# A change to a kernel

A Trainium2 kernel in Tile. Each change is traced through the code before it is run; then its result is given, and at the end why.

## The kernel

This version passes the check below.

~~~python
from contextlib import ExitStack, nullcontext
import concourse.bass as bass
import concourse.tile as tile
from concourse import mybir
from concourse.masks import make_identity, make_upper_triangular
from concourse._compat import with_exitstack
F32 = mybir.dt.float32
I32 = mybir.dt.int32
AF = mybir.ActivationFunctionType
ALU = mybir.AluOpType
AX = mybir.AxisListType
SP = mybir.EngineType.SP
ORDERED = {SP, mybir.EngineType.PE, mybir.EngineType.DVE, mybir.EngineType.Activation}
P = 128
NG = 64
D = 256
KD = D // P
E = 8
TT = 4
TB = TT * P
NEG_BIG = 9000000000000000.0
LN_EPS = 1e-5
ALPHA = 0.2
SL = 256
ST = SL // P
ROW = [D + 2, D + 4]
META = D
@with_exitstack
def adj_ffn_kernel(
    ctx: ExitStack,
    tc: tile.TileContext,
    x: bass.AP,
    adj: bass.AP,
    gnn_w: list,
    gnn_a: list,
    router: list,
    w1: list,
    b1: list,
    w2: list,
    b2: list,
    bg: bass.AP,
    gbias: bass.AP,
    out: bass.AP,
):
    nc = tc.nc
    N = x.shape[0]
    NT = N // P
    NB = N // TB
    CUT = NB // 2 + 1
    CAP = N + 2 * SL
    SB = 2 * TB // SL
    FIRST = 3
    LAG = 2
    LATE = 2
    SR = SB * LAG
    SF = SR + E - 1
    KS = (2 * LAG + 2) * SB // 2
    HC = [w.shape[2] // P for w in w1]
    O2 = [KD * h * P for h in HC]
    OB2 = [o + h * D for o, h in zip(O2, HC)]
    OB1 = [o + D for o in OB2]
    WC = [o + h for o, h in zip(OB1, HC)]
    const = ctx.enter_context(tc.tile_pool(name="const", bufs=1))
    work = ctx.enter_context(tc.tile_pool(name="work", bufs=3))
    small = ctx.enter_context(tc.tile_pool(name="small", bufs=2))
    slot = ctx.enter_context(tc.tile_pool(name="slot", bufs=2))
    ps_c = ctx.enter_context(tc.tile_pool(name="ps_c", bufs=2, space=bass.MemoryType.PSUM))
    ps_s = ctx.enter_context(tc.tile_pool(name="ps_s", bufs=1, space=bass.MemoryType.PSUM))
    x_t = x.rearrange("(b t p) d -> b p t d", t=TT, p=P)
    adj_t = adj.rearrange("(b t p) j -> b p t j", t=TT, p=P)
    out_t = out.rearrange("(b t p) d -> b p t d", t=TT, p=P)
    def dram(name, shape):
        return nc.dram_tensor(name, shape, F32, kind="Internal").ap()
    lists = [dram(f"lists{l}", (E * CAP + E * SL, ROW[l])) for l in range(2)]
    bcat = [dram(f"bcat{l}", (E, P, D + HC[l])) for l in range(2)]
    mid = dram("mid", (N, D))
    res = [dram(f"res{i}", (2 * N, D)) for i in range(2)]
    mid_t = mid.rearrange("(b t p) d -> b p t d", t=TT, p=P)
    res_t = [r.rearrange("(b t p k) d -> b p t (k d)", t=TT, p=P, k=2) for r in res]
    sums_t = [mid_t, out_t]
    def part(b):
        return int(b >= CUT)
    ident = const.tile([P, P], F32, name="ident")
    make_identity(nc, ident)
    imod = const.tile([P, NG], F32, name="imod")
    nc.gpsimd.tensor_tensor(imod, ident[:, 0:NG], ident[:, NG : 2 * NG], ALU.add)
    same = const.tile([P, P], F32, name="same")
    nc.gpsimd.memset(same, 0.0)
    for g in range(2):
        r = slice(g * NG, (g + 1) * NG)
        nc.gpsimd.memset(same[r, r], 1.0)
    nhalf = const.tile([P, TT], F32, name="nhalf")
    nc.gpsimd.memset(nhalf, -0.5)
    before = const.tile([P, P], F32, name="before")
    make_upper_triangular(nc, before, 1.0, diag=False)
    ones = const.tile([P, P], F32, name="ones")
    nc.gpsimd.memset(ones, 1.0)
    order = const.tile([P, E], F32, name="order")
    eidx = const.tile([P, 2 * E + 1], F32, name="eidx")
    start = const.tile([P, E], F32, name="start")
    upto = const.tile([P, E, E], F32, name="upto")
    nc.gpsimd.memset(upto, 0.0)
    for e in range(E):
        nc.gpsimd.memset(order[:, e : e + 1], float(E - e))
        nc.gpsimd.memset(start[:, e : e + 1], float(e * CAP))
        nc.gpsimd.memset(upto[:, e, 0 : e + 1], 1.0)
    for e in range(2 * E + 1):
        nc.gpsimd.memset(eidx[:, e : e + 1], float(e))
    pad = const.tile([P, ST, ROW[1]], F32, name="pad")
    nc.gpsimd.memset(pad, 0.0)
    nc.gpsimd.memset(pad[:, :, META : META + 1], float(2 * N))
    nc.gpsimd.memset(pad[:, :, META + 1 : META + 2], -1.0)
    pT_bd = [const.tile([P, TT, P], F32, name=f"pT_bd{i}") for i in range(3)]
    for t in pT_bd:
        nc.gpsimd.memset(t, 0.0)
    gw, av = [], []
    def load_gw(l):
        gw.append(const.tile([P, KD, D + 2], F32, name=f"gw{l}"))
        av.append(const.tile([P, KD, 2], F32, name=f"av{l}"))
        nc.sync.dma_start(
            out=gw[l][:, :, 0:D], in_=gnn_w[l].rearrange("(k p) f -> p k f", p=P)
        )
        nc.sync.dma_start(out=av[l], in_=gnn_a[l])
    def make_gw(l):
        wt = work.tile([P, KD, D], F32, tag="xt", name=f"wt{l}", bufs=2)
        for o in range(KD):
            pt = ps_c.tile([P, D], F32, tag="a", name=f"pwt{l}_{o}")
            for k in range(KD):
                nc.tensor.transpose(
                    pt[:, k * P : (k + 1) * P], gw[l][:, k, o * P : (o + 1) * P], ident
                )
            nc.scalar.copy(wt[:, o, :], pt)
        for k in range(KD):
            pa = ps_c.tile([P, 2], F32, tag="a", name=f"pa{l}_{k}")
            for o in range(KD):
                nc.tensor.matmul(
                    pa,
                    lhsT=wt[:, o, k * P : (k + 1) * P],
                    rhs=av[l][:, o, :],
                    start=(o == 0),
                    stop=(o == KD - 1),
                )
            nc.scalar.copy(gw[l][:, k, D : D + 2], pa)
    rw = [const.tile([P, KD, E], F32, name=f"rw{l}") for l in range(2)]
    gb2 = const.tile([P, 2, E], F32, name="gb2")
    def load_router():
        for l in range(2):
            nc.sync.dma_start(out=rw[l], in_=router[l].rearrange("(k p) e -> p k e", p=P))
        nc.sync.dma_start(out=gb2[:, 0, :], in_=bg.partition_broadcast(P))
        nc.sync.dma_start(out=gb2[:, 1, :], in_=gbias.partition_broadcast(P))
    def counted(name, shape, pattern, base, mult):
        ti = work.tile(shape, I32, tag="ee", name=f"{name}_i")
        nc.gpsimd.iota(ti, pattern=pattern, base=base, channel_multiplier=mult)
        t = const.tile(shape, F32, name=name)
        nc.vector.tensor_copy(t, ti)
        return t
    def gather_biases(l):
        tb = work.tile([P, E, D + HC[l]], F32, tag="yb", name=f"tb{l}", bufs=2)
        nc.sync.dma_start(
            out=tb[:, :, 0:D],
            in_=b2[l].rearrange("e d -> (e d)").partition_broadcast(P).rearrange(
                "p (e d) -> p e d", e=E
            ),
        )
        nc.sync.dma_start(out=tb[:, :, D : D + HC[l]], in_=b1[l])
        if l == 0:
            nc.vector.tensor_scalar(tb[:, :, 0:D], tb[:, :, 0:D], -2.0, None, ALU.add)
        return tb
    def put_biases(l, tb):
        nc.sync.dma_start(out=bcat[l].rearrange("e p d -> p e d"), in_=tb)
    def ln_stats(xb, name):
        st = small.tile([P, TT, 6], F32, tag="st", name=f"st_{name}")
        mv = small.tile([P, TT, 2], F32, tag="mv", name=f"mv_{name}", bufs=4)
        for t in range(TT):
            nc.vector.bn_stats(st[:, t, :], xb[:, t, :])
            nc.vector.bn_aggr(mv[:, t, :], st[:, t, :])
        ve = small.tile([P, TT], F32, tag="ve", name=f"ve_{name}")
        nc.vector.tensor_scalar(ve, mv[:, :, 1], LN_EPS, None, ALU.add)
        rs = small.tile([P, TT], F32, tag="rs", name=f"rs_{name}", bufs=4)
        nc.gpsimd.tensor_tensor(rs, ve, nhalf, ALU.pow)
        return mv, rs
    def ln_apply(xb, stats, outs, name):
        mv, rs = stats
        nb = small.tile([P, TT], F32, tag="nb", name=f"nb_{name}", bufs=4)
        nc.vector.scalar_tensor_tensor(nb, mv[:, :, 0], -1.0, rs, ALU.mult, ALU.mult)
        for t in range(TT):
            nc.scalar.activation(
                outs(t), xb[:, t, :], AF.Identity, bias=nb[:, t : t + 1], scale=rs[:, t : t + 1]
            )
        return nb
    def transposed(src, tag, ptag, name, both):
        xt = work.tile([P, KD, TB], F32, tag=tag, name=f"xt_{name}", bufs=2)
        for k in range(KD):
            pt = ps_c.tile([P, TB], F32, tag=ptag, name=f"pt_{name}_{k}")
            for t in range(TT):
                nc.tensor.transpose(
                    pt[:, t * P : (t + 1) * P], src[:, t, k * P : (k + 1) * P], ident
                )
            if k % 2 == 0 and not both:
                nc.vector.tensor_copy(xt[:, k, :], pt)
            else:
                nc.scalar.copy(xt[:, k, :], pt)
        return xt
    def attend(l, b, blk):
        name = f"g{l}_{b}"
        xs, yb, ai = blk["in"]
        for i in range(2):
            for t in range(TT * l * i // 2, TT * l * (i + 1) // 2):
                for k in range(2):
                    nc.vector.scalar_tensor_tensor(
                        xs[:, t, :],
                        yb[:, t, k * D : (k + 1) * D],
                        cs[:, b * TT + t, k : k + 1],
                        xs[:, t, :],
                        ALU.mult,
                        ALU.add,
                    )
            yield
        stats = ln_stats(xs, name)
        m = work.tile([P, TT, NG], F32, tag="cap", name=f"cap_{name}")
        nc.gpsimd.tensor_scalar(m, ai, 0.0, -NEG_BIG, ALU.is_le, ALU.mult)
        yield
        xn = work.tile([P, TT, D], F32, tag="xn", name=f"xn_{name}", bufs=2)
        ln_apply(xs, stats, lambda t: xn[:, t, :], name)
        yield
        xt = transposed(xn, "xt", "a", name, l == 0 and b < FIRST)
        yield
        wh = work.tile([P, TT, D + 2], F32, tag="wh", name=f"wh_{name}")
        for t in range(TT):
            pw = ps_c.tile([P, D + 2], F32, tag="a", name=f"pw_{name}_{t}")
            for k in range(KD):
                nc.tensor.matmul(
                    pw,
                    lhsT=xt[:, k, t * P : (t + 1) * P],
                    rhs=gw[l][:, k, :],
                    start=(k == 0),
                    stop=(k == KD - 1),
                )
            nc.scalar.copy(wh[:, t, :], pw)
        yield
        sm2 = work.tile([P, TT, NG], F32, tag="sm2", name=f"sm2_{name}")
        nc.vector.tensor_tensor(
            sm2,
            imod.unsqueeze(1).to_broadcast([P, TT, NG]),
            wh[:, :, D + 1 : D + 2].to_broadcast([P, TT, NG]),
            ALU.mult,
        )
        yield
        pe = ps_c.tile([P, TT, NG], F32, tag="a", name=f"pe_{name}")
        nc.tensor.matmul(pe, lhsT=same, rhs=sm2, start=True, stop=False)
        nc.tensor.matmul(
            pe,
            lhsT=ident,
            rhs=wh[:, :, D : D + 1].to_broadcast([P, TT, NG]),
            start=False,
            stop=True,
        )
        ee = work.tile([P, TT, NG], F32, tag="ee", name=f"ee_{name}")
        if l == 1:
            nc.scalar.copy(ee, pe)
            nc.vector.scalar_tensor_tensor(ee, ee, ALPHA, ee, ALU.mult, ALU.max)
            nc.vector.tensor_tensor(ee, ee, m, ALU.add)
        else:
            nc.vector.tensor_tensor(ee, pe, m, ALU.add)
        mx = small.tile([P, TT], F32, tag="emx", name=f"emx_{name}")
        nc.vector.tensor_reduce(mx, ee, AX.X, ALU.max, negate=True)
        sm = small.tile([P, TT], F32, tag="esm", name=f"esm_{name}")
        for t in range(TT):
            nc.scalar.activation(
                ee[:, t, :], ee[:, t, :], AF.Exp, bias=mx[:, t : t + 1],
                accum_out=sm[:, t : t + 1],
            )
        yield
        rc = small.tile([P, TT], F32, tag="erc", name=f"erc_{name}")
        nc.vector.reciprocal(rc, sm)
        nc.vector.tensor_tensor(ee, ee, rc.unsqueeze(2).to_broadcast([P, TT, NG]), ALU.mult)
        yield
        pp = ps_c.tile([NG, TT, P], F32, tag="a", name=f"pp_{name}")
        for t in range(TT):
            nc.tensor.transpose(pp[:, t, :], ee[:, t, :], ident)
        pT = pT_bd[(NB * l + b) % 3]
        nc.vector.tensor_copy(pT[0:NG, :, 0:NG], pp[:, :, 0:NG])
        nc.scalar.copy(pT[NG:P, :, NG:P], pp[:, :, NG:P])
        yield
        po, ex = [], []
        for h in range(TT // 2):
            po.append(ps_c.tile([P, 2, D], F32, tag="a", name=f"po_{name}_{h}"))
            for j in range(2):
                nc.tensor.matmul(
                    po[h][:, j, :],
                    lhsT=pT[:, 2 * h + j, :],
                    rhs=wh[:, 2 * h + j, 0:D],
                    start=True,
                    stop=True,
                )
            ex.append(work.tile([P, 2, D], F32, tag="ex", name=f"ex_{name}_{h}"))
            nc.scalar.activation(ex[h], po[h], AF.Exp)
        yield
        xb = work.tile([P, TT, D], F32, tag="xb", name=f"xb_{name}")
        blk["xb"] = xb
        rs = [slice(2 * h, 2 * h + 2) for h in range(TT // 2)]
        for h, r in enumerate(rs):
            nc.vector.scalar_tensor_tensor(xb[:, r, :], po[h], 0.0, xs[:, r, :], ALU.max, ALU.add)
        yield
        for h, r in enumerate(rs):
            nc.vector.scalar_tensor_tensor(
                xb[:, r, :], ex[h], 1.0, xb[:, r, :], ALU.min, ALU.add
            )
    def largest(lg, name):
        mx = small.tile([P, TT], F32, tag="mx", name=f"mx_{name}", bufs=4)
        nc.vector.tensor_reduce(mx, lg, AX.X, ALU.max)
        eq = small.tile([P, TT, E], F32, tag="eq", name=f"eq_{name}")
        nc.vector.tensor_tensor(
            eq, lg, mx.unsqueeze(2).to_broadcast([P, TT, E]), ALU.is_equal
        )
        nc.vector.tensor_tensor(
            eq, eq, order.unsqueeze(1).to_broadcast([P, TT, E]), ALU.mult
        )
        mo = small.tile([P, TT], F32, tag="mo", name=f"mo_{name}", bufs=4)
        nc.vector.tensor_reduce(mo, eq, AX.X, ALU.max)
        oh = small.tile([P, TT, E], F32, tag="oh", name=f"oh_{name}", bufs=4)
        nc.vector.tensor_tensor(
            oh, eq, mo.unsqueeze(2).to_broadcast([P, TT, E]), ALU.is_equal
        )
        return mx, mo, oh
    cs = const.tile([P, NT, 2], F32, name="cs")
    base = [start, start]
    done = [None, None]
    written = [[], []]
    filled = [[], []]
    summed = []
    def unordered(group, ins, keep=()):
        tc.declare_no_dep(
            ins.ins, group=group, keep=[i.ins for i in keep], reason="different rows"
        )
        tc.add_to_no_dep_group(group, ins.ins)
    def route(l, b, blk):
        name = f"r{l}_{b}"
        xb = blk["xb"]
        stats = ln_stats(xb, name)
        yield
        tn = work.tile([P, TT, ROW[1]], F32, tag="tn", name=f"tn_{name}")
        nb = ln_apply(xb, stats, lambda t: tn[:, t, 0:D], name)
        if l == 0:
            rs1 = small.tile([P, TT], F32, tag="rs1", name=f"rs1_{name}")
            nc.vector.tensor_scalar(rs1, stats[1], 1.0, None, ALU.add)
        yield
        tT = transposed(tn, "tT", "r", name, l == 0 and b < FIRST)
        yield
        pl = ps_c.tile([P, TT, E], F32, tag="r", name=f"pl_{name}")
        for t in range(TT):
            for k in range(KD):
                nc.tensor.matmul(
                    pl[:, t, :],
                    lhsT=tT[:, k, t * P : (t + 1) * P],
                    rhs=rw[l][:, k, :],
                    start=(k == 0),
                    stop=(k == KD - 1),
                )
        lg = small.tile([P, TT, E], F32, tag="lg", name=f"lg_{name}")
        if l == 0:
            nc.vector.tensor_copy(lg, pl)
        else:
            nc.vector.tensor_tensor(lg, pl, gb2[:, 0:1, :].to_broadcast([P, TT, E]), ALU.add)
            nc.vector.tensor_tensor(lg, lg, gb2[:, 1:2, :].to_broadcast([P, TT, E]), ALU.add)
        m1, o1, oh1 = largest(lg, f"{name}a")
        if l == 0:
            for t in range(TT):
                nc.scalar.activation(
                    xb[:, t, :], xb[:, t, :], AF.Identity, bias=nb[:, t : t + 1],
                    scale=rs1[:, t : t + 1],
                )
        ins = nc.scalar.dma_start(out=sums_t[l][b], in_=xb)
        if l == 1:
            unordered("sums", ins)
            summed.append(ins)
        yield
        l2 = small.tile([P, TT, E], F32, tag="l2", name=f"l2_{name}")
        nc.vector.scalar_tensor_tensor(l2, oh1, -1e30, lg, ALU.mult, ALU.add)
        m2, o2, oh2 = largest(l2, f"{name}b")
        mm = small.tile([P, TT, E], F32, tag="mm", name=f"mm_{name}")
        nc.vector.tensor_tensor(mm, oh1, oh2, ALU.add)
        q = small.tile([P, TT], F32, tag="q", name=f"q_{name}")
        nc.vector.tensor_tensor(q, m2, m1, ALU.subtract)
        yield
        nc.scalar.activation(q, q, AF.Exp)
        yield
        r = slice(b * TT, (b + 1) * TT)
        c1 = small.tile([P, TT], F32, tag="c1", name=f"c1_{name}")
        nc.vector.tensor_scalar(c1, q, 1.0, None, ALU.add)
        nc.vector.tensor_scalar(
            tn[:, :, META + 1 : META + 2], o1.unsqueeze(2), -1.0, float(E), ALU.mult, ALU.add
        )
        if l == 0:
            nc.vector.tensor_copy(tn[:, :, META : META + 1], token2[:, r].unsqueeze(2))
            w1st, w2nd, less = cs[:, r, 0:1], cs[:, r, 1:2], 0.0
        else:
            nc.vector.tensor_copy(tn[:, :, META : META + 1], token[:, r].unsqueeze(2))
            w1st, w2nd, less = tn[:, :, META + 2 : META + 3], tn[:, :, META + 3 : META + 4], 1.0
        nc.vector.reciprocal(w1st, c1.unsqueeze(2))
        nc.vector.scalar_tensor_tensor(
            w2nd, q.unsqueeze(2), less, w1st, ALU.subtract, ALU.mult
        )
        yield
        pn = ps_c.tile([P, 2, TT * E], F32, tag="r", name=f"pn_{name}")
        mf = mm.rearrange("p t e -> p (t e)")
        nc.tensor.matmul(pn[:, 0, :], lhsT=before, rhs=mf, start=True, stop=True)
        nc.tensor.matmul(pn[:, 1, :], lhsT=ones, rhs=mf, start=True, stop=True)
        at = small.tile([P, TT + 1, E], F32, tag="at", name=f"at_{name}", bufs=3)
        nc.vector.tensor_copy(at[:, 0, :], base[l])
        for t in range(TT):
            nc.vector.tensor_tensor(
                at[:, t + 1, :], at[:, t, :], pn[:, 1, t * E : (t + 1) * E], ALU.add
            )
        base[l] = at[:, TT, :]
        ps = small.tile([P, TT, E], F32, tag="ps", name=f"ps_{name}")
        nc.vector.tensor_tensor(
            ps, pn[:, 0, :].rearrange("p (t e) -> p t e", e=E), at[:, 0:TT, :], ALU.add
        )
        pos = small.tile([P, 2, TT], F32, tag="pos", name=f"pos_{name}")
        for k, oh in enumerate((oh1, oh2)):
            nc.vector.tensor_tensor(oh, oh, ps, ALU.mult)
            nc.vector.tensor_reduce(pos[:, k, :], oh, AX.X, ALU.add)
        ix = small.tile([P, 2, TT], I32, tag="ix", name=f"ix_{name}")
        nc.vector.tensor_copy(ix, pos)
        yield
        wr = []
        for t in range(TT):
            for k in range(2):
                late = l == 1 and b >= NB - LATE
                if late and len(wr) in (2, 5):
                    yield
                with tc.issue_after(slots.last[-1].ins) if late else nullcontext():
                    ins = nc.gpsimd.indirect_dma_start(
                        out=lists[l],
                        out_offset=bass.IndirectOffsetOnAxis(ap=ix[:, k, t : t + 1], axis=0),
                        in_=tn[:, t, 0 : ROW[l]],
                        in_offset=None,
                    )
                unordered(f"lists{l}", ins, keep=filled[l])
                wr.append(ins)
        written[l].append(wr)
        yield
        if b - (CUT if b >= CUT and l == 0 else 0) >= LAG:
            slots.take(l, b, SB, plan(l, f"p{l}_{b}", SB))
        if b == NB - 1 or (l == 0 and b == CUT - 1):
            bi = small.tile([P, E], I32, tag="bi", name=f"bi{l}_{b}")
            nc.vector.tensor_copy(bi, base[l])
            yield
            for e, at in zip(range(0, E, 2), rests(l, f"p{l}_{b}r")):
                fill_up(l, bi, range(e, e + 2))
                yield
            slots.take(l, b, SF, (*at, sum(written[l], [])), True)
    def fill_up(l, bi, es):
        wr = []
        for e in es:
            r = nc.values_load(
                bi[0:1, e : e + 1], engines=[SP], min_val=0, max_val=E * CAP - SL,
                skip_runtime_bounds_check_because="a list ends within its room",
            )
            ins = nc.sync.dma_start(
                out=lists[l][bass.ds(r, SL), :].rearrange("(t p) d -> p t d", p=P),
                in_=pad[:, :, 0 : ROW[l]],
            )
            unordered(f"lists{l}", ins)
            wr.append(ins)
        written[l].append(wr)
        filled[l].extend(wr)
    def waiting(lf, name):
        gt = small.tile([P, E, KS], F32, tag="gt", name=f"gt_{name}")
        nc.vector.tensor_tensor(
            gt,
            lf.unsqueeze(2).to_broadcast([P, E, KS]),
            steps.unsqueeze(1).to_broadcast([P, E, KS]),
            ALU.is_gt,
        )
        ns = small.tile([P, E], F32, tag="ns", name=f"ns_{name}", bufs=3)
        nc.vector.tensor_reduce(ns, gt, AX.X, ALU.add)
        return ns
    def summed_up(out, ns, name):
        cu = small.tile([P, E, E], F32, tag="cu", name=f"cu_{name}")
        nc.vector.tensor_tensor(cu, upto, ns.unsqueeze(1).to_broadcast([P, E, E]), ALU.mult)
        nc.vector.tensor_reduce(out, cu, AX.X, ALU.add)
    def took(l, ns, name):
        du = small.tile([P, E + 1], F32, tag="du", name=f"du2_{name}", bufs=3)
        nc.vector.tensor_copy(du[:, E : E + 1], done[l][:, E : E + 1])
        nc.vector.tensor_tensor(du[:, 0:E], done[l][:, 0:E], ns, ALU.add)
        done[l] = du
    def plan(l, name, n):
        if done[l] is None:
            du = small.tile([P, E + 1], F32, tag="du", name=f"du_{name}", bufs=3)
            nc.vector.tensor_scalar(du, eidx[:, 0 : E + 1], float(CAP // SL), None, ALU.mult)
            done[l] = du
        lf = small.tile([P, E], F32, tag="lf", name=f"lf_{name}")
        nc.vector.scalar_tensor_tensor(lf, done[l][:, 0:E], -float(SL), base[l], ALU.mult, ALU.add)
        nc.vector.tensor_scalar(lf, lf, float(SL - 1), None, ALU.subtract)
        ns = waiting(lf, name)
        cum = small.tile([P, E], F32, tag="cum", name=f"cum_{name}")
        summed_up(cum, ns, name)
        ge = small.tile([P, n, E], F32, tag="ge", name=f"ge_{name}")
        nc.vector.tensor_tensor(
            ge,
            cum.unsqueeze(1).to_broadcast([P, n, E]),
            snum[:, 0:n].unsqueeze(2).to_broadcast([P, n, E]),
            ALU.is_le,
        )
        es = small.tile([P, SF], F32, tag="es", name=f"es_{name}", bufs=5)
        nc.vector.tensor_reduce(es[:, 0:n], ge, AX.X, ALU.add)
        pv = small.tile([P, E], F32, tag="pv", name=f"pv_{name}")
        nc.vector.tensor_tensor(pv, cum, ns, ALU.subtract)
        w = small.tile([P, E], F32, tag="w", name=f"w_{name}")
        nc.vector.tensor_tensor(w, done[l][:, 0:E], pv, ALU.subtract)
        nc.vector.tensor_tensor(
            ge,
            eidx[:, 0:E].unsqueeze(1).to_broadcast([P, n, E]),
            es[:, 0:n].unsqueeze(2).to_broadcast([P, n, E]),
            ALU.is_equal,
        )
        nc.vector.tensor_tensor(ge, ge, w.unsqueeze(1).to_broadcast([P, n, E]), ALU.mult)
        us = small.tile([P, SF], F32, tag="us", name=f"us_{name}")
        nc.vector.tensor_reduce(us[:, 0:n], ge, AX.X, ALU.add)
        tab = small.tile([P, 2, SF], I32, tag="tab", name=f"tab_{name}", bufs=5)
        nc.vector.tensor_tensor(tab[:, 0, 0:n], us[:, 0:n], snum[:, 0:n], ALU.add)
        nc.vector.tensor_scalar(tab[:, 1, 0:n], es[:, 0:n], float(E - 1), None, ALU.min)
        tk = small.tile([P, E], F32, tag="tk", name=f"tk_{name}")
        nc.vector.tensor_scalar(tk, pv, -1.0, float(n), ALU.mult, ALU.add)
        nc.vector.scalar_tensor_tensor(tk, tk, 0.0, ns, ALU.max, ALU.min)
        took(l, tk, name)
        return es, tab, sum(written[l], [])
    def rests(l, name):
        lf = small.tile([P, E], F32, tag="lf", name=f"lf_{name}")
        nc.vector.scalar_tensor_tensor(lf, done[l][:, 0:E], -float(SL), base[l], ALU.mult, ALU.add)
        ns = waiting(lf, name)
        nc.vector.tensor_scalar(lf, lf, float(P), None, ALU.subtract)
        pairs = waiting(lf, f"{name}p")
        cc = small.tile([P, 2 * E], F32, tag="cc", name=f"cc_{name}", bufs=1)
        nc.vector.tensor_scalar(cc[:, 0:E], pairs, 2.0, None, ALU.mult)
        nc.vector.tensor_tensor(cc[:, E : 2 * E], ns, pairs, ALU.subtract)
        yield
        cum = small.tile([P, 2 * E], F32, tag="cum2", name=f"cum_{name}", bufs=1)
        summed_up(cum[:, 0:E], cc[:, 0:E], f"{name}p")
        summed_up(cum[:, E : 2 * E], cc[:, E : 2 * E], name)
        nc.vector.tensor_scalar(
            cum[:, E : 2 * E], cum[:, E : 2 * E], cum[:, E - 1 : E], None, ALU.add
        )
        np_ = small.tile([P, 1], F32, tag="np", name=f"np_{name}", bufs=1)
        nc.vector.tensor_scalar(np_, cum[:, E - 1 : E], 0.5, None, ALU.mult)
        at = small.tile([P, SF], F32, tag="hat", name=f"hat_{name}", bufs=1)
        nc.vector.scalar_tensor_tensor(at, sful, np_, snum, ALU.min, ALU.add)
        yield
        ge = work.tile([P, SF, 2 * E + 1], F32, tag="ee", name=f"ge_{name}")
        nc.vector.tensor_tensor(
            ge[:, :, 0 : 2 * E],
            cum.unsqueeze(1).to_broadcast([P, SF, 2 * E]),
            at.unsqueeze(2).to_broadcast([P, SF, 2 * E]),
            ALU.is_le,
        )
        vs = small.tile([P, SF], F32, tag="vs", name=f"vs_{name}", bufs=1)
        nc.vector.tensor_reduce(vs, ge[:, :, 0 : 2 * E], AX.X, ALU.add)
        yield
        w = small.tile([P, 2 * E + 1], F32, tag="w2", name=f"w_{name}", bufs=1)
        nc.vector.tensor_tensor(w[:, 0 : 2 * E], cc, cum, ALU.subtract)
        for i in range(2):
            wi = w[:, i * E : (i + 1) * E]
            nc.vector.scalar_tensor_tensor(wi, done[l][:, 0:E], 2.0, wi, ALU.mult, ALU.add)
        nc.vector.tensor_tensor(w[:, E : 2 * E], w[:, E : 2 * E], cc[:, 0:E], ALU.add)
        nc.vector.tensor_scalar(
            w[:, 2 * E : 2 * E + 1], done[l][:, E : E + 1], 2.0, -2.0 * SR, ALU.mult, ALU.add
        )
        nc.vector.tensor_tensor(
            ge,
            eidx.unsqueeze(1).to_broadcast([P, SF, 2 * E + 1]),
            vs.unsqueeze(2).to_broadcast([P, SF, 2 * E + 1]),
            ALU.is_equal,
        )
        nc.vector.tensor_tensor(
            ge, ge, w.unsqueeze(1).to_broadcast([P, SF, 2 * E + 1]), ALU.mult
        )
        us = small.tile([P, SF], F32, tag="us", name=f"us_{name}")
        nc.vector.tensor_reduce(us, ge, AX.X, ALU.add)
        tab = small.tile([P, 2, SF], I32, tag="tab", name=f"tab_{name}", bufs=5)
        nc.vector.tensor_tensor(tab[:, 0, :], us, at, ALU.add)
        es = small.tile([P, SF], F32, tag="es", name=f"es_{name}", bufs=5)
        nc.vector.tensor_scalar(es, vs, float(E), -float(E), ALU.is_ge, ALU.mult)
        nc.vector.tensor_tensor(es, es, vs, ALU.add)
        nc.vector.tensor_scalar(tab[:, 1, :], es, float(E - 1), None, ALU.min)
        took(l, ns, name)
        bu = small.tile([P, E], F32, tag="bu", name=f"bu_{name}")
        nc.vector.tensor_scalar(bu, done[l][:, 0:E], float(SL), None, ALU.mult)
        base[l] = bu
        yield es, tab
    def fetch(sl, name):
        l, rows = sl["l"], P if sl["rest"] else SL
        xg = slot.tile([P, ST, ROW[1]], F32, tag="xg", name=f"xg_{name}", bufs=8)
        for s, r in sl["of"]:
            n = (r.stop - r.start) * P
            u = nc.values_load(
                sl["tab"][0:1, 0, s : s + 1], engines=[SP], min_val=0,
                max_val=(E * CAP + E * SL - n) // rows,
                skip_runtime_bounds_check_because="the plan's places are within the lists",
            )
            ins = nc.sync.dma_start(
                out=xg[:, r, 0 : ROW[l]],
                in_=lists[l][bass.ds(u * rows, n), :].rearrange("(t p) d -> p t d", p=P),
            )
            unordered(f"lists{l}", ins, keep=sl["filled"])
        return xg
    class Slots:
        def __init__(self):
            self.all = []
            self.need = []
            self.nf = self.nw = self.nx = self.nh = self.ny = 0
            self.limit = 0
            self.ready = None
            self.last = []
        def take(self, l, b, n, plan, rest=False):
            es, tab, ins = plan
            slots = [[(s, slice(0, ST))] for s in range(SR if rest else n)]
            if rest:
                for i, s in enumerate(range(SR, n, ST)):
                    of = [(s + t, slice(t, t + 1)) for t in range(min(ST, n - s))]
                    k = (ST + 1) * i + ST if l == 0 else 2 * i + 1 if len(of) > 1 else len(slots)
                    slots.insert(k, of)
            for of in slots:
                self.all.append(
                    {"l": l, "of": of, "es": es, "tab": tab, "filled": ins, "wc": [],
                     "part": part(b), "sums": list(summed), "rest": rest,
                     "st": of[-1][1].stop}
                )
                self.need.extend((len(self.all) - 1, s) for s, _ in of)
        def fetch(self):
            self.limit = self.nf
            while self.nf < min(len(self.all), self.ny + 8):
                sl = self.all[self.nf]
                sl["xg"] = fetch(sl, f"s{self.nf}")
                self.nf += 1
        def weights(self):
            k, s = self.need[self.nw]
            sl = self.all[k]
            l = sl["l"]
            e = nc.values_load(
                sl["tab"][0:1, 1, s : s + 1], engines=[SP], min_val=0, max_val=E - 1,
                skip_runtime_bounds_check_because="the plan's experts are below E",
            )
            wc = slot.tile([P, WC[l]], F32, tag="wc", name=f"wc_s{self.nw}", bufs=4)
            self.nw += 1
            nc.sync.dma_start(
                out=wc[:, 0 : O2[l]].rearrange("p (k f) -> p k f", k=KD),
                in_=w1[l][bass.ds(e, 1), :, :].rearrange("o (k p) f -> p (o k) f", p=P),
            )
            nc.sync.dma_start(
                out=wc[:, O2[l] : OB2[l]].rearrange("p (k f) -> p k f", k=HC[l]),
                in_=w2[l][bass.ds(e, 1), :, :].rearrange("o (k p) f -> p (o k) f", p=P),
            )
            nc.sync.dma_start(
                out=wc[:, OB2[l] : WC[l]],
                in_=bcat[l][bass.ds(e, 1), :, :].rearrange("o p f -> (o p) f"),
            )
            sl["wc"].append(wc)
        def ahead(self):
            used = sum(len(sl["of"]) for sl in self.all[: self.ny])
            while self.nw < min(used + 4, len(self.need)):
                self.weights()
        def x(self):
            k = self.nx
            if k == min(self.limit, self.nf) or k > self.nh + 1:
                return
            self.nx += 1
            sl = self.all[k]
            self.ahead()
            xg = sl["xg"]
            px = ps_s.tile([P, KD, SL], F32, bufs=4, tag="hy", name=f"px_s{k}")
            st, rest, whole = sl["st"], sl["rest"], len(sl["of"]) == 1
            for c in range(KD):
                for t in range(st):
                    nc.tensor.transpose(
                        px[:, c, t * P : (t + 1) * P], xg[:, t, c * P : (c + 1) * P], ident
                    )
            xT = slot.tile([P, KD, SL], F32, tag="xT", name=f"xT_s{k}")
            nc.vector.tensor_copy(xT[:, :, 0 : st * P], px[:, :, 0 : st * P])
            sl["xT"] = xT
            to = slot.tile([P, ST], I32, tag="to", name=f"to_s{k}", bufs=8)
            sl["to"] = to[:, 0:st]
            at, first, s = xg[:, 0:st, META], xg[:, 0:st, META + 1], sl["of"][0][0]
            if whole:
                ne, by = first, sl["es"][:, s : s + 1]
            else:
                ne, by = slot.tile([P, ST], F32, tag="ne", name=f"ne_s{k}"), 0.0
                nc.vector.tensor_tensor(ne, first, sl["es"][:, s : s + ST], ALU.not_equal)
            if sl["l"] == 0:
                nc.vector.scalar_tensor_tensor(sl["to"], ne, by, at, ALU.not_equal, ALU.add)
                return
            if rest:
                sl["place"] = place[:, 0:st] if whole else place[:, 0:1].to_broadcast([P, ST])
                free = slot.tile([P, ST], F32, tag="free", name=f"free_s{k}")
                nc.vector.tensor_tensor(free[:, 0:st], at, sl["place"], ALU.subtract)
                le = slot.tile([P, ST, SL], F32, tag="le", name=f"le_s{k}", bufs=1)
                for _, r in sl["of"]:
                    n = (r.stop - r.start) * P
                    for t in range(r.start, r.stop):
                        nc.vector.tensor_scalar(
                            le[:, t, 0:n], places[:, 0:n], free[:, t : t + 1], None, ALU.is_ge
                        )
                sl["le"] = le
            else:
                nc.vector.tensor_copy(sl["to"], at)
            cf = slot.tile([P, ST], F32, tag="cf", name=f"cf_s{k}", bufs=6)
            sl["cf"] = cf
            nc.vector.scalar_tensor_tensor(
                cf[:, 0:st], ne, by, xg[:, 0:st, META + 3], ALU.not_equal, ALU.mult
            )
            nc.vector.tensor_tensor(cf[:, 0:st], cf[:, 0:st], xg[:, 0:st, META + 2], ALU.add)
        def spare(self, k):
            sl = self.all[k]
            st = sl["st"]
            at = sl["xg"][:, 0:st, META]
            le = sl["le"]
            pu = ps_c.tile([P, ST], F32, tag="r", name=f"pu_s{k}")
            for _, r in sl["of"]:
                for u in range(r.start, r.stop):
                    c = (u - r.start) * P
                    for t in range(r.start, r.stop):
                        nc.tensor.matmul(
                            pu[:, u : u + 1],
                            lhsT=le[:, t, c : c + P],
                            rhs=ones[:, 0:1],
                            start=(t == r.start),
                            stop=(t == r.stop - 1),
                        )
            ix = slot.tile([P, ST], F32, tag="ix", name=f"ix_s{k}")
            ix = ix[:, 0:st]
            nc.vector.scalar_tensor_tensor(ix, sl["place"], -2.0 * N, pu[:, 0:st], ALU.add, ALU.add)
            nc.vector.scalar_tensor_tensor(ix, at, 2.0 * N, ix, ALU.is_equal, ALU.mult)
            nc.vector.tensor_tensor(sl["to"], ix, at, ALU.add)
        def h(self):
            k = self.nh
            self.weighted()
            if k == self.nx or k == self.ny + 2:
                return
            self.nh += 1
            sl = self.all[k]
            l = sl["l"]
            wc, xT = sl["wc"], sl["xT"]
            hT = slot.tile([P, HC[l], SL], F32, tag="hT", name=f"hT_s{k}")
            for f in range(0, HC[l], 2):
                ph = ps_s.tile([P, 2, SL], F32, tag="hy", name=f"ph_s{k}_{f}", bufs=4)
                cols = [slice(r.start * P, r.stop * P) for _, r in sl["of"]]
                for j in range(2):
                    for w, r in zip(wc, cols):
                        for c in range(KD):
                            o = c * HC[l] * P + (f + j) * P
                            nc.tensor.matmul(
                                ph[:, j, r],
                                lhsT=w[:, o : o + P],
                                rhs=xT[:, c, r],
                                start=(c == 0),
                                stop=(c == KD - 1),
                            )
                for j in range(2):
                    for w, r in zip(wc, cols):
                        nc.scalar.activation(
                            hT[:, f + j, r], ph[:, j, r], AF.Gelu if l == 0 else AF.Relu,
                            bias=w[:, OB1[l] + f + j : OB1[l] + f + j + 1],
                        )
            sl["hT"] = hT
            if l == 1 and sl["rest"]:
                self.spare(k)
        def y(self):
            k = self.ny
            self.weighted()
            if k == self.nh:
                return
            self.ny += 1
            sl = self.all[k]
            l = sl["l"]
            wc, hT = sl["wc"], sl["hT"]
            py = ps_s.tile([P, ST, D], F32, tag="hy", name=f"py_s{k}", bufs=4)
            ys = slot.tile([P, ST, D], F32, tag="ys", name=f"ys_s{k}", bufs=4)
            for w, (_, r) in zip(wc, sl["of"]):
                for t in range(r.start, r.stop):
                    for f in range(HC[l]):
                        nc.tensor.matmul(
                            py[:, t, :],
                            lhsT=hT[:, f, t * P : (t + 1) * P],
                            rhs=w[:, O2[l] + f * D : O2[l] + (f + 1) * D],
                            start=(f == 0),
                            stop=(f == HC[l] - 1),
                        )
                nc.vector.tensor_tensor(
                    ys[:, r, :],
                    py[:, r, :],
                    w[:, OB2[l] : OB1[l]].unsqueeze(1).to_broadcast([P, r.stop - r.start, D]),
                    ALU.add,
                )
            sl["ys"] = ys
            for t in range(sl["st"]):
                if l == 0:
                    ins = nc.gpsimd.indirect_dma_start(
                        out=res[sl["part"]],
                        out_offset=self.row(sl, t),
                        in_=ys[:, t, :],
                        in_offset=None,
                        bounds_check=2 * N - 1,
                        oob_is_err=False,
                    )
                    unordered(f"res{sl['part']}", ins)
            if l == 1:
                self.ready = k
            self.ahead()
        def row(self, sl, t):
            return bass.IndirectOffsetOnAxis(ap=sl["to"][:, t : t + 1], axis=0)
        def weighted(self):
            k = self.ready
            if k is None:
                return
            self.ready = None
            sl = self.all[k]
            ys, cf = sl["ys"], sl["cf"]
            now = []
            for t in range(sl["st"]):
                nc.scalar.activation(
                    ys[:, t, :], ys[:, t, :], AF.Identity, scale=cf[:, t : t + 1]
                )
                ins = nc.gpsimd.indirect_dma_start(
                    out=out,
                    out_offset=self.row(sl, t),
                    in_=ys[:, t, :],
                    in_offset=None,
                    compute_op=ALU.add,
                )
                both = now if len(sl["of"]) > 1 else []
                unordered("sums", ins, keep=self.last + sl["sums"] + both)
                now.append(ins)
            self.last = now
    def load_block(l, b, first=None):
        tag, bufs = ("yb", 2) if l == 0 and b == FIRST else ("xs", 3)
        xs = work.tile([P, TT, D], F32, tag=tag, name=f"xs{l}_{b}", bufs=bufs)
        yb = None
        nc.sync.dma_start(out=xs, in_=(mid_t if l else x_t)[b])
        if first:
            first()
        if l:
            yb = work.tile([P, TT, 2 * D], F32, tag="yb", name=f"yb{l}_{b}", bufs=2)
            nc.sync.dma_start(out=yb, in_=res_t[part(b)][b])
        ai = work.tile([P, TT, NG], I32, tag="adj", name=f"adj{l}_{b}")
        nc.sync.dma_start(out=ai, in_=adj_t[b])
        return xs, yb, ai
    def rest_of_lists(l):
        for e in range(E):
            r = E * CAP + e * SL
            nc.sync.dma_start(
                out=lists[l][r : r + SL, :].rearrange("(t p) d -> p t d", p=P),
                in_=pad[:, :, 0 : ROW[l]],
            )
    slots = Slots()
    blks = [{"l": l, "b": b} for l in range(2) for b in range(NB)]
    def there(i):
        return 0 <= i < len(blks) and blks[i]
    def load(i, first=None):
        if there(i):
            k = blks[i]
            if k["l"]:
                assert all(s["l"] or s["part"] != part(k["b"]) for s in slots.all[slots.ny :])
            k["in"] = load_block(k["l"], k["b"], first)
            k["a"] = attend(k["l"], k["b"], k)
    def a(i, n=1):
        if there(i):
            for _ in range(n):
                next(blks[i]["a"], None)
    def r(i, n=1):
        if there(i):
            k = blks[i]
            if "r" not in k:
                k["r"] = route(k["l"], k["b"], k)
            for _ in range(n):
                next(k["r"], None)
    h, y, x = slots.h, slots.y, slots.x
    load(0, lambda: load_gw(0))
    load(1)
    load(2)
    load_router()
    load(FIRST)
    a(0, 3)
    make_gw(0)
    a(0)
    a(1, 3)
    token2 = counted("token2", [P, NT], [[2 * P, NT]], 0, 2)
    token = counted("token", [P, NT], [[P, NT]], 0, 1)
    place = counted("place", [P, ST], [[P, ST]], 0, 1)
    att = lambda b: [(a, b, 2)] + [(a, b)] * 8 + [(a, b, 2), (a, b)]
    chains = [
        (0, att(0)[3:] + [(r, 0)] * 10),
        (1, att(1)[2:] + [(r, 1)] * 10),
        (2, att(2) + [(r, 2)] * 9),
        (8, att(3) + [(r, 3)] * 2),
        (12, [(a, 4, 2), (a, 4), (a, 4)]),
    ]
    turn = 0
    while any(c for _, c in chains):
        for first, chain in chains:
            if turn >= first and chain:
                stage, *what = chain.pop(0)
                stage(*what)
        if turn == 2:
            places = counted("places", [P, SL], [[1, SL]], 0, 0)
            steps = counted("steps", [P, KS], [[SL, KS]], 0, 0)
            snum = counted("snum", [P, SF], [[1, SF]], 0, 0)
            sful = const.tile([P, SF], F32, name="sful")
            nc.vector.tensor_scalar(sful, snum, float(SR), None, ALU.min)
            tb = gather_biases(0)
        if turn == 5:
            put_biases(0, tb)
            load_gw(1)
            tb = gather_biases(1)
            put_biases(1, tb)
        if turn in (6, 8):
            load(4 + (turn - 6) // 2)
        if turn == 11:
            make_gw(1)
            for l in range(2):
                rest_of_lists(l)
        turn += 1
    r(2, 2)
    slots.fetch()
    slots.ahead()
    ctx.enter_context(tc.manual_schedule(engines=ORDERED))
    for t in range(FIRST, len(blks)):
        n = t + 1
        more = slots.nf - slots.ny > SB or len(slots.all) - slots.ny > SB
        if t + 3 != NB:
            load(t + 3)
        a(n)
        h()
        x()
        a(n)
        r(t - 1)
        a(n)
        h()
        r(t)
        slots.fetch()
        if more:
            x()
        a(n)
        r(t)
        early = n < len(blks) and blks[n]["l"] == 1
        if t + 2 != NB:
            a(t + 2)
        if early:
            a(n)
        if not early:
            a(n)
        y()
        r(t - 1)
        if t + 2 != NB:
            a(t + 2)
        (h if more else x)()
        a(n)
        r(t)
        y()
        r(t - 1)
        if t == len(blks) - 1:
            slots.fetch()
        a(t + 2, 1 + 2 * (t + 2 == NB))
        if more:
            x()
        a(n)
        r(t)
        x()
        h()
        r(t - 1)
        a(n)
        if more:
            y()
        x()
        r(t - 1)
        a(n)
        h()
        r(n)
        y()
        a(t + 2)
        r(t - 1)
        r(t)
        r(t)
        y()
        slots.fetch()
        x()
        r(n)
        r(t)
        if t + 3 == NB:
            load(t + 3)
    r(len(blks) - 1)
    h()
    x()
    turn = 0
    while slots.ny < len(slots.all):
        h()
        x()
        y()
        r(len(blks) - 1, 2 if turn == 2 else 1)
        slots.fetch()
        turn += 1
    slots.weighted()
def kernel(**inputs):
    import numpy as _np
    import concourse.bacc as _bacc
    from concourse.bass_utils import run_bass_kernel_spmd as _run
    a = {n: _np.ascontiguousarray(v) for n, v in inputs.items()}
    def laid(v):
        return _np.ascontiguousarray(v)
    def scores(v):
        return laid(v.reshape(2, KD, P).transpose(2, 1, 0))
    def hidden(v):
        return laid(v.reshape(E, -1, P).transpose(2, 0, 1))
    nc = _bacc.Bacc("TRN2", target_bir_lowering=False, num_devices=1)
    arrays = {}
    def given(name, v):
        arrays[f"in_{name}_dram"] = v
        return nc.dram_tensor(
            f"in_{name}_dram", v.shape, mybir.dt.from_np(v.dtype), kind="ExternalInput"
        ).ap()
    n, g, d = a["x"].shape
    args = [
        given("x", a["x"].reshape(n * g, d)),
        given("adj", a["adj"].reshape(n * g, g)),
        [given(f"gnn_w{l}", a[f"L{l}_gnn_W"]) for l in range(2)],
        [given(f"gnn_a{l}", scores(a[f"L{l}_gnn_a"])) for l in range(2)],
        [given("router0", laid(a["L0_ffn_router_w"].T)), given("router1", a["L1_ffn_Wg"])],
        [given("w1_0", a["L0_ffn_w1"]), given("w1_1", a["L1_ffn_W1"])],
        [given("b1_0", hidden(a["L0_ffn_b1"])), given("b1_1", hidden(a["L1_ffn_b1"]))],
        [given("w2_0", a["L0_ffn_w2"]), given("w2_1", a["L1_ffn_W2"])],
        [given("b2_0", a["L0_ffn_b2"]), given("b2_1", a["L1_ffn_b2"])],
        given("bg", a["L1_ffn_bg"]),
        given("bias", a["L1_ffn_bias"]),
    ]
    out = nc.dram_tensor("out_dram", (n * g, d), F32, kind="ExternalOutput").ap()
    with tile.TileContext(nc) as tc:
        adj_ffn_kernel(tc, *args, out)
    r = _run(nc, [arrays], core_ids=[0])
    return r.results[0]["out_dram"].reshape(n, g, d)
~~~

## The check

Each version is built for the chip and then run in the instruction-level simulator with its race detector on. The run must end, and the outputs must be finite and agree with the reference within bounds. A version can fail by a data race, a semaphore race, a deadlock, NaN or inf, wrong values, a read of memory that it has not written, or a refusal by the build. The simulator fills memory that was never written with NaN and refuses most reads of bytes that still belong to an earlier tile. Tile gives a tile its slot at its first write; tiles of one tag take their slots in the order in which the code first writes them, while other ready work may be reordered; a deadlock over slots is found when the kernel is built. The race detector takes semaphore waits and drains, with what follows from them, as order. Queue order serves between TensorE's matmuls and transposes, except in the row-tile case below; on another engine it does not order a compute instruction's write after an earlier compute instruction's read, whatever the distance. It also counts as data races, when nothing orders them, two engines on one PSUM bank and 32-partition quadrant, reads included; two matmuls from different row tiles of one tiling mode into one bank and quadrant; and two Pool instructions in which different Q7 cores both read or both write the same 16 partitions, the cores being counted from each operand's start partition. A wait on an engine's compute instruction covers its earlier compute instructions. Most reads of SBUF or PSUM bytes last written under another tensor's name are refused, padding included.

## Change 1, to the kernel above

~~~diff
--- before.py
+++ after.py
@@ -421,15 +421,18 @@
         for k, oh in enumerate((oh1, oh2)):
             nc.vector.tensor_tensor(oh, oh, ps, ALU.mult)
             nc.vector.tensor_reduce(pos[:, k, :], oh, AX.X, ALU.add)
+        yield
+        apart = l == 1 or b >= FIRST
+        late = l == 1 and b >= NB - LATE
         ix = small.tile([P, 2, TT], I32, tag="ix", name=f"ix_{name}")
-        nc.vector.tensor_copy(ix, pos)
-        yield
         wr = []
         for t in range(TT):
+            if apart and t:
+                yield
+            if apart or not t:
+                r = slice(t, t + 1 if apart else TT)
+                nc.vector.tensor_copy(ix[:, :, r], pos[:, :, r])
             for k in range(2):
-                late = l == 1 and b >= NB - LATE
-                if late and len(wr) in (2, 5):
-                    yield
                 with tc.issue_after(slots.last[-1].ins) if late else nullcontext():
                     ins = nc.gpsimd.indirect_dma_start(
                         out=lists[l],
@@ -933,11 +936,13 @@
         h()
         x()
         a(n)
+        r(t - 2)
         r(t - 1)
         a(n)
         h()
+        r(t - 2)
+        r(t - 1)
         r(t)
-        slots.fetch()
         if more:
             x()
         a(n)
@@ -958,8 +963,7 @@
         r(t)
         y()
         r(t - 1)
-        if t == len(blks) - 1:
-            slots.fetch()
+        slots.fetch()
         a(t + 2, 1 + 2 * (t + 2 == NB))
         if more:
             x()
@@ -996,7 +1000,7 @@
         h()
         x()
         y()
-        r(len(blks) - 1, 2 if turn == 2 else 1)
+        r(len(blks) - 1, 2 if turn in (1, 2) else 1)
         slots.fetch()
         turn += 1
     slots.weighted()
~~~

### Trace

1. The hunks.
- Hunk 1, `route`: the copy `ix <- pos` moves behind the yield. With `apart = l == 1 or b >= FIRST` it is split into one copy per `t`, with a yield before t = 1, 2, 3. The two `late` yields go. It touches tags `ix` and `pos` (small, bufs 2), `tn` (bufs 3) and `lists[l]`.
- Hunk 2, main loop: two `r(t - 2)` and one `r(t - 1)` are added, and the early `slots.fetch()` is removed.
- Hunk 3: the middle `slots.fetch()` becomes unconditional.
- Hunk 4: the tail advances the last route twice at turns 1 and 2.

2. Segments of `route`, one per `next`. 1 stats; 2 `ln_apply`; 3 `transposed`; 4 logits and sums DMA; 5 second largest; 6 Exp; 7 meta; 8 positions.
- Old: 9 all scatters; 10 plan/`take` (and `bi` for final blocks); 11 to 14 `fill_up`; 15 `take` of the rests.
- New, `apart` blocks: 9 to 12 scatters of t = 0..3; 13 plan/`take`; 14 to 17 `fill_up`; 18 `take` of the rests.
- Blocks 0 to 2 of layer 0 keep the old numbering: `not t` copies `slice(0, TT)` once.

3. Calls per trip after the change. `r(n)`: 2 (segments 1, 2). `r(t)`: 7 (after the second `h`, after `a(n)`, before the `y`, after `more: x`, the pair, the last one), giving segments 3 to 9. `r(t - 1)`: 7, giving segments 10 to 16. `r(t - 2)`: 2, giving 17 and 18. The total is 18, exactly what a final block needs. Within a trip, segments 10 and 11 come at the top, 12 after the first `y`, 13 before the middle `fetch`, then 14 to 16. Block 3 has 2 segments from the prologue and fits. Block 2 has 11 by `r(2, 2)` and is finished unless it is CUT-1.

4. Can a scatter read `ix` before it is written? `ix[:, :, r]` for t is copied directly before the two DMAs that read `ix[:, k, t : t + 1]`. The copy covers both k, so every index read has a writer. The operand is fp32 to I32 on VectorE, a strided [P, 2, 1] view with 4-byte elements, which is aligned. The rebound name `r` is not used after the loop in `route`.

5. Slots under longer lifetimes.
- `ix`(b): first written at the end of trip b, last read in segment 12 of trip b+1. `ix`(b+1) is first written at the end of trip b+1. Two buffers suffice.
- `pos`(b): written late in trip b, last read in segment 12 of trip b+1, before `pos`(b+1) in segment 8.
- `tn`(b): written in the last `r(n)` region of trip b-1, read until trip b+1. `tn`(b+2) is written at the end of trip b+1, so at most three are live against 3.
- `at` (bufs 3): `base[l]` is read at plan in trip b+1, before segment 8 of b+1.

6. Does plan(b) see a `base` that runs ahead of the written scatters? Plan is the 4th `r(t - 1)` of trip b+1. By then `r(t)` has run three times (segments 3, 4, 5 of block b+1), and segment 8 is the 6th call. `base[l]` is therefore block b's, and `written[l]` holds block b's eight scatters, appended in segment 12. The fetch keeps them through `keep=sl["filled"]`.

7. Block c = CUT-1 of layer 0. `rests` runs in segments 14 to 17 and sets `base[l] = bu` only in its 4th stage, segment 17.
- Old: segments 11 to 14 were the 3rd to 6th `r(t - 1)` of trip c+1. The 6th stood before the pair `r(t); r(t)`, so segment 8 of block c+1 read `bu`.
- New: segment 16 is the last in trip c+1, and segment 17 comes at the top of trip c+2. Segment 8 of block c+1 runs in trip c+1, the 6th `r(t)`, and reads the unrounded `base[0]`.

This holds whenever c >= FIRST, that is NB >= 6. The input sizes are not printed. If NB were 4, then c = 2, finished in the prologue with 11 of its 15 segments and the rest at trip 3. The prologue loads `load(4)`, `load(5)` and `a(4, ...)` outside the layer-change handling, while the `t + 3 == NB` handling needs NB >= 6. Hence NB >= 6 and c >= 3.

8. Following the fault. Block c+1 takes positions from the old base B_e, so its scatters target rows B_e onward in each list. `fill_up` for block c writes `pad` into rows `[bi, bi + SL)` with `bi` = B_e, the same rows.
- Experts 0 to 5 are filled in segments 14 to 16 of trip c+1, before block c+1's scatters. These carry `keep=filled[l]`, so the t = 0 scatter (segment 9, end of trip c+1) is ordered after those fills.
- Experts 6 and 7 are filled in segment 17, at the first `r(t - 2)` of trip c+2, after the t = 0 scatters were traced. That fill is declared `unordered(f"lists{l}", ins)` with no keep, so nothing orders it against those scatters.
- The t = 0 scatters carry 128 tokens and 256 choices over 8 experts. Experts 6 and 7 almost surely receive rows from B_6 and B_7 onward, inside the padded range.

This is two DMA writes to the same DRAM bytes, one from the SP queue and one from Pool. The Trainium skill, "DMA: Bandwidth & Descriptors", states that only the completion semaphore orders DMAs.

9. Could another wait order them? The fill's `values_load` waits on the `bi` copy, a VectorE instruction traced mid trip c+1, before the scatter. SP fetches at the end of trip c+1 keep only scatters up to block c, and they precede segment 9. `load(t + 3)` at the top of trip c+2 waits on `xs`/`adj` releases by compute engines, not on the Pool DMA. In the other direction, the scatter waits on its `ix` copy and on earlier fills; no VectorE instruction before that copy depends on a fill traced later. Both directions are open.

10. Further consequences. The rest slots are taken in segment 18 with `written` up to the fills. Their fetches read rows from B_e on, while block c+1's scatters write them without being kept: a second race. `base[0] = bu` then discards block c+1's counts. Some of its rows are processed with part 0 into `res[0]` or overwritten by pad, whereas `res_t[part(b)]` for b = CUT reads `res[1]`, which would give NaN or wrong values later.

11. Remaining places.
- Block NB-1 of layer 0 has no successor in layer 0. Its rests arrive at trip NB+1. The assert in `load` concerns the same part only, and part-1 blocks load from trip NB+CUT-3 on.
- The part-0 rests are taken at trip CUT+1, about half a trip later than before. The assert for layer-1 block 0 fires at the end of trip NB-3 if those slots are not drained, which depends on the unprinted NB.
- The last block gets 9 segments in the loop, 10 after it, then 11, 13 (take), 15, 16, 17, 18 over turns 0 to 5. The tail loop must still have slots pending until then; the backlog at the end, with takes at mid-trip, makes this plausible but it is not certain.

12. Weighing. A build assertion is possible for small NB but is not shown by the printed lines. The unordered overlap of the expert 6 and 7 pad fill with block CUT's first scatters in `lists[0]` follows from the trace order on every schedule, and it occurs midway through layer 0, before any NaN or wrong value reaches layer 1. The forecast is a data race.

Verdict before the run: it fails with a data race (chance of passing: 5 in 100).

### Result

The version failed with a data race.

~~~text
RaceCondition: Single-core race (core 0)
WRITE(lists0) without proper synchronization with prior op WRITE(lists0) that updates DMASW0_49 to 256, but this WRITE only waited on DMASW0_49 >= 240. Both are SDMA packets (numbered per (queue, engine) ring, over the whole run, in the order their producers registered them): prior is packet #120 on SWDGE queue 0 (qPoolDynamic) engine 0; current is packets on HWDGE queue of SP (qSPDynamicHW) engines 0,1,2,3,4,5,6,7,8,9,10,11,12,13,14,15 (#176 on engine 0): different DMA queues, and nothing but a waited semaphore orders packets across queues. Remedy: wait the earlier DMA's semaphore before issu [cut]
Prior Instruction I-3955 :  PL DMACopy wait:S[DVE_49]>=918 out=[dt.float32@lists0_set:[[258, 71680], [1, 258]]] in=[dt.float32@tn_r0_9_3462_set:[[1040, 128], [1, 258]], dt.int32@ix_r0_9_3951_set:[[8, 128], [1, 1]], R[Pool_last_index_3953]] queue=qPoolDynamic mode=Copy oob_is_err=True cce_op=AluOpType.bypass single_packet=False ant_dge_precooked=False  update:S[DMASW0_49]+=16
Current Instruction I-4034 :  SP DMACopy wait:S[DMAHW2_49]>=368 out=[dt.float32@lists0_set:R[SP_tmp_20092][[258, 128], [33024, 2], [1, 258]], R64[SP_bcreg1_lo:SP_bcreg1_hi]] in=[dt.float32@pad_139_set:[[520, 128], [260, 2], [1, 258]], R64[SP_bcreg1_lo:SP_bcreg1_hi]] queue=qSPDynamicHW mode=Copy oob_is_err=True cce_op=AluOpType.bypass single_packet=False ant_dge_precooked=True  update:S[DMAHW2_49]+=16
~~~

## Trying a fix

Step 8 found it: prior I-3955 scatters `tn_r0_9`, so CUT is 9; current I-4034, SP's `pad` write, waits only for DMASW0_49 >= 240, not 256. The message is cut after its remedy. Block 8 must finish segments 16 to 18 before block 9's segment 8; the last `r(t - 1)` can.

~~~diff
--- before.py
+++ after.py
@@ -983,5 +983,5 @@
         y()
         a(t + 2)
-        r(t - 1)
+        r(t - 1, 3 if t == CUT else 1)
         r(t)
         r(t)
~~~

In trip CUT all four fills and `base[l] = bu` now precede block 9's positions; its scatters keep the fills and start at `bu`. The rests are taken just before the pair, as before the change, so the part assert should find its slots drained. Layer 0's last block has no successor on its list. What weighs against is a fault in layer 1 or the tail that the early stop hid. Chance of passing: 77 in 100.

The patched version passed the check.

The run confirms the cure; it was not run on a chip. The part assert held and the tail ran through. No order beyond need is added. "must finish segments 16 to 18" is too strong: segment 17 sets `bu` and issues the last fill; the `take` in 18 could follow block 9's segment 8. The message is cut within its remedy, not after it. For block 8 the spacing of these segments is given up. No hunk was tested alone.

## Why change 1 failed

A `keep` list orders a DMA only after instructions already traced, and only a waited semaphore orders DMAs on different queues; the second rule is the message's and that of the Trainium skill, "DMA: Bandwidth & Descriptors". Before the change, all four `fill_up` calls and `bu` preceded the next block's positions. A chip would go wrong too: pad rows and token rows can overwrite each other, and `bu` discards block 9's counts.

The trace in hindsight. The forecast of a data race was right. Steps 7 and 8 decided it, by the real cause.

Step 7 has one false count: "segments 11 to 14 were the 3rd to 6th `r(t - 1)`". The old trip had six such calls covering segments 10 to 15, so 11 to 14 were the 2nd to 5th and the 6th was the `take`. The conclusion stands. Step 2's old numbering leaves out the two `late` blocks of layer 1, whose two yields put the scatters in 9 to 11 and the plan in 12; the cause does not rest on it. Step 8 gives the DMA rule too broadly: within one ring a later packet's write does come after an earlier packet's read. The two writes here are on different queues, so its conclusion holds.

Step 7's "NB >= 6" was inferred without printed sizes. The message's 71680 rows equal 8·(N + 512) + 8·256, so N = 8192, NB = 16 and c = 8. Step 11's assertion doubt is settled: the kernel built. Its tail doubt is settled by the patched version, which keeps the tail as changed and passed. Step 10's second race and lost counts are not shown by the message; both stem from the late `bu`, and the patched version lacks them.

To carry over. When yields are added to a generator that the main loop advances by counted calls, renumber its segments and check that state it hands to the next block (`base[l]`, `filled[l]`) is still set before that block's segment reads it.
